# FFN pass: double-buffered scaled inner activations and a reordered Vector and Pool schedule; attention: narrower value products for the low half of the weights

A Trainium2 kernel in raw Bass, reviewed for correctness before it was run.

## The reference

~~~python
import numpy as np
import jax
import jax.numpy as jnp
def _softmax(x, axis=-1):
    return jax.nn.softmax(x, axis=axis)
def _gelu(x):
    return jax.nn.gelu(x, approximate=True)
def _silu(x):
    return jax.nn.silu(x)
def _sigmoid(x):
    return jax.nn.sigmoid(x)
def _layernorm(x, axis=-1, eps=1e-05):
    m = jnp.mean(x, axis=axis, keepdims=True)
    v = jnp.var(x, axis=axis, keepdims=True)
    return (x - m) / jnp.sqrt(v + eps)
def _scatter_add(tgt, idx, src, axis=0):
    return tgt.at[idx].add(src)
def _segment_sum(src, seg, n):
    return jax.ops.segment_sum(src, seg, n)
kernel_name = 'mk_macaron_d1_jaxref_r4_582f08'
def setup_inputs(seed: int=0):
    np.random.seed(seed)
    _w = jnp.asarray
    def _L0_attn_setup():
        import jax, jax.numpy as jnp
        import numpy as np
        B, S, HID = (2, 512, 256)
        H, DH = (16, 64)
        RAMP = 32
        NEG = -1000000000.0
        def _split_heads(x):
            b, s, _ = x.shape
            return x.reshape(b, s, H, DH).transpose(0, 2, 1, 3)
        key = jax.random.key(seed)
        ks = jax.random.split(key, 6)
        sc = 1.0 / np.sqrt(HID)
        return {'query': jax.random.normal(ks[0], (B, S, HID), dtype=jnp.float32), 'Wq': jax.random.normal(ks[1], (HID, H * DH), dtype=jnp.float32) * sc, 'Wk': jax.random.normal(ks[2], (HID, H * DH), dtype=jnp.float32) * sc, 'Wv': jax.random.normal(ks[3], (HID, H * DH), dtype=jnp.float32) * sc, 'Wo': jax.random.normal(ks[4], (H * DH, HID), dtype=jnp.float32) * sc, 'span_val': jax.random.uniform(ks[5], (1, H, 1, 1), dtype=jnp.float32, minval=0.0, maxval=0.2)}
    _L0_attn_in = _L0_attn_setup()
    def _L0_ffn_setup():
        import jax, jax.numpy as jnp
        import numpy as np
        BLOCK = 16
        _GRID = jnp.array([0.0, 0.5, 1.0, 1.5, 2.0, 3.0, 4.0, 6.0], dtype=jnp.float32)
        _MID = jnp.array([0.25, 0.75, 1.25, 1.75, 2.5, 3.5, 5.0], dtype=jnp.float32)
        def fp4_quant_dequant(x):
            shape = x.shape
            xb = x.reshape(shape[:-1] + (shape[-1] // BLOCK, BLOCK))
            scale = jnp.max(jnp.abs(xb), axis=-1, keepdims=True) / 6.0
            scale = jnp.maximum(scale, jnp.float32(1e-12))
            xn = xb / scale
            idx = jnp.searchsorted(_MID, jnp.abs(xn))
            q = _GRID[idx] * jnp.sign(xn) * scale
            return q.reshape(shape)
        def fp4_linear(x, w):
            xq = fp4_quant_dequant(x)
            wq = fp4_quant_dequant(w)
            return jnp.einsum('bsk,nk->bsn', xq, wq)
        key = jax.random.key(seed)
        k1, k2, k3, k4 = jax.random.split(key, 4)
        H, I = (256, 704)
        x = jax.random.normal(k1, (4, 1024, H), dtype=jnp.float32)
        w_gate = jax.random.normal(k2, (I, H), dtype=jnp.float32) * 0.02
        w_up = jax.random.normal(k3, (I, H), dtype=jnp.float32) * 0.02
        w_down = jax.random.normal(k4, (H, I), dtype=jnp.float32) * 0.02
        return {'x': x, 'w_gate': w_gate, 'w_up': w_up, 'w_down': w_down}
    _L0_ffn_in = _L0_ffn_setup()
    _d = {'L0_attn_query': _L0_attn_in['query'], 'L0_attn_Wq': _L0_attn_in['Wq'], 'L0_attn_Wk': _L0_attn_in['Wk'], 'L0_attn_Wv': _L0_attn_in['Wv'], 'L0_attn_Wo': _L0_attn_in['Wo'], 'L0_attn_span_val': _L0_attn_in['span_val'], 'L0_ffn_w_gate': _L0_ffn_in['w_gate'], 'L0_ffn_w_up': _L0_ffn_in['w_up'], 'L0_ffn_w_down': _L0_ffn_in['w_down']}
    _x0 = _d['L0_attn_query']
    _d['L0_attn_query'] = jax.random.normal(jax.random.fold_in(jax.random.key(seed), 1), (8, 1024, 256), dtype=_x0.dtype)
    del _x0
    return _d
def reference(L0_attn_query, L0_attn_Wq, L0_attn_Wk, L0_attn_Wv, L0_attn_Wo, L0_attn_span_val, L0_ffn_w_gate, L0_ffn_w_up, L0_ffn_w_down):
    def _L0_attn_ref(query, Wq, Wk, Wv, Wo, span_val):
        import jax, jax.numpy as jnp
        import numpy as np
        B, S, HID = (2, 512, 256)
        H, DH = (16, 64)
        RAMP = 32
        NEG = -1000000000.0
        def _split_heads(x):
            b, s, _ = x.shape
            return x.reshape(b, s, H, DH).transpose(0, 2, 1, 3)
        q = _split_heads(query @ Wq)
        k = _split_heads(query @ Wk)
        v = _split_heads(query @ Wv)
        w = jnp.einsum('bhqd,bhkd->bhqk', q, k) / DH
        s = q.shape[2]
        causal = jnp.triu(jnp.full((s, s), NEG, dtype=w.dtype), k=1)
        w = w + causal[None, None]
        w = jax.nn.softmax(w, axis=-1)
        attn_span = jnp.float32(s)
        tmpl = jnp.arange(s, dtype=jnp.float32).reshape(1, 1, 1, s)
        mask = jnp.clip((tmpl + span_val * attn_span) / (RAMP + 1), 0.0, 1.0)
        w = w * mask
        w = w / (jnp.sum(w, axis=-1, keepdims=True) + 1e-08)
        out = jnp.einsum('bhqk,bhkd->bhqd', w, v)
        out = out.transpose(0, 2, 1, 3).reshape(out.shape[0], s, H * DH)
        return out @ Wo
    def _L0_ffn_ref(x, w_gate, w_up, w_down):
        import jax, jax.numpy as jnp
        import numpy as np
        BLOCK = 16
        _GRID = jnp.array([0.0, 0.5, 1.0, 1.5, 2.0, 3.0, 4.0, 6.0], dtype=jnp.float32)
        _MID = jnp.array([0.25, 0.75, 1.25, 1.75, 2.5, 3.5, 5.0], dtype=jnp.float32)
        def fp4_quant_dequant(x):
            shape = x.shape
            xb = x.reshape(shape[:-1] + (shape[-1] // BLOCK, BLOCK))
            scale = jnp.max(jnp.abs(xb), axis=-1, keepdims=True) / 6.0
            scale = jnp.maximum(scale, jnp.float32(1e-12))
            xn = xb / scale
            idx = jnp.searchsorted(_MID, jnp.abs(xn))
            q = _GRID[idx] * jnp.sign(xn) * scale
            return q.reshape(shape)
        def fp4_linear(x, w):
            xq = fp4_quant_dequant(x)
            wq = fp4_quant_dequant(w)
            return jnp.einsum('bsk,nk->bsn', xq, wq)
        gate = fp4_linear(x, w_gate)
        y = fp4_linear(x, w_up)
        h = jax.nn.silu(gate) * y
        return fp4_linear(h, w_down)
    x = L0_attn_query
    x = x + 0.5 * _L0_ffn_ref(_layernorm(x, axis=-1), L0_ffn_w_gate, L0_ffn_w_up, L0_ffn_w_down)
    x = x + _L0_attn_ref(_layernorm(x, axis=-1), L0_attn_Wq, L0_attn_Wk, L0_attn_Wv, L0_attn_Wo, L0_attn_span_val)
    x = x + 0.5 * _L0_ffn_ref(_layernorm(x, axis=-1), L0_ffn_w_gate, L0_ffn_w_up, L0_ffn_w_down)
    return x
_drawn_inputs = setup_inputs
def setup_inputs(seed=0):
    import zlib
    import numpy as np
    out = dict(_drawn_inputs(seed))
    spreads = {}
    factors = {'L0_attn_span_val': 24.762}
    for name, (base, spread) in spreads.items():
        noise = np.random.default_rng([zlib.crc32(name.encode()), seed]).standard_normal(out[name].shape)
        drawn = base * np.exp(spread * noise) if base else spread * noise
        out[name] = jnp.asarray(drawn.astype(out[name].dtype))
    for name, factor in factors.items():
        out[name] = (out[name] * factor).astype(out[name].dtype)
    return out
~~~

## The kernel before

This version passed the check below.

Parts that the change does not touch are left out, as marked.

~~~python
from contextlib import ExitStack
import concourse.bass as bass
from concourse import mybir
F32 = mybir.dt.float32
F32R = mybir.dt.float32r
BF16 = mybir.dt.bfloat16
F16 = mybir.dt.float16
I32 = mybir.dt.int32
ALU = mybir.AluOpType
ACT = mybir.ActivationFunctionType
AX = mybir.AxisListType
P = 128
BATCH, SEQ, HID = 8, 1024, 256
HEADS, DH = 16, 64
INNER = 704
TOKENS = BATCH * SEQ
QB = 16
KT = HID // P
IT = -(-INNER // P)
IPAD = IT * P
HALF_I = INNER // 2
XB, HB = HID // QB, INNER // QB
MACROS = TOKENS // (2 * P)
UNROLL = 4
LN_EPS = 1e-5
MIN_SCALE = 1e-12
SIXTH = 1.0 / 6.0
TIE = 1.0 + 2.0 ** -22
EXP_MASK = 0x7F800000
ROUND = 1.5 * 2.0 ** 22
PAIRS = HEADS // 2
TWINS = PAIRS // 2
QT = SEQ // P
class Sems:
# ... lines 35 to 37 left out
    def __call__(self, name):
        if name not in self.known:
            self.known[name] = self.nc.alloc_semaphore(f"{self.tag}_{name}")
        return self.known[name]
    def give_back(self):
        self.nc.all_engine_barrier()
        self.nc.clear_and_free_semaphores(list(self.known.values()))
        self.nc.all_engine_barrier()
def blocks_of(ap):
    return ap.rearrange("p (b e) -> p b e", e=QB)
def per_block(scale, n):
    return scale.unsqueeze(2).broadcast_to([scale.shape[0], n, QB])
def ffn_weights(nc, ctx, args, wgt):
    sb = lambda name, shape, dt=F32: ctx.enter_context(nc.sbuf_tensor("prep_" + name, shape, dt))
# ... lines 52 to 58 left out
    ps = ctx.enter_context(nc.psum_tensor("prep_ps", [P, 4, 1024], F32))
# ... lines 60 to 67 left out
    def load(sp):
        sp.wait_ge(sem("raw_zeroed"), 3)
        for g, name in enumerate(("gate", "up")):
            full = args[name][0:(IT - 1) * P, :].rearrange("(t p) k -> p t k", p=P)
            sp.dma_start(raw[g][:, :(IT - 1) * HID].rearrange("p (t k) -> p t k", k=HID), full).then_inc(sem(f"raw{g}"), 16)
            sp.dma_start(raw[g][0:INNER - (IT - 1) * P, (IT - 1) * HID:], args[name][(IT - 1) * P:, :]).then_inc(sem(f"raw{g}"), 16)
        sp.dma_start(raw[2][:].rearrange("p (t k) -> p t k", k=INNER),
                     args["down"].rearrange("(t p) k -> p t k", p=P)).then_inc(sem("raw2"), 16)
    def on_pool(pool):
        nc.gpsimd.memset(ident[:], 0.0).then_inc(sem("ident_zeroed"), 1)
        pool.wait_ge(sem("ident_zeroed"), 1)
        nc.gpsimd.affine_select(out=ident[:], in_=ident[:], compare_op=ALU.not_equal, fill=1.0, base=0,
# ... lines 80 to 117 left out
    def on_tensor(pe):
        pe.wait_ge(sem("ident"), 1)
        for i, (g, k) in enumerate(groups):
# ... lines 121 to 123 left out
            for t in range(IT):
                at = t * HID + k * P if g < 2 else k * IPAD + t * P
                last = nc.tensor.transpose(ps[:, i % 4, t * P:(t + 1) * P], wq[g][:, at:at + P], ident[:])
            last.then_inc(sem("turned"), 1)
    def on_scalar(act, between):
# ... lines 129 to 134 left out
AHEAD_X = 3
FIRST, LAST = -4, MACROS + 3
WIDE = 2 * INNER + 2 * HID
XCOL = 2 * INNER
NB = WIDE // QB
def ffn_pass(nc, tag, src, dst, dram, wgt, reload):
    with ExitStack() as ctx:
        sb = lambda name, shape, dt=F32: ctx.enter_context(nc.sbuf_tensor(f"{tag}_{name}", shape, dt))
# ... lines 143 to 149 left out
        power = sb("power", [P, 2])
        var_eps, rstd = (sb(n, [P, 2, 2]) for n in ("var_eps", "rstd"))
        raw = sb("raw", [P, WIDE])
        unit = sb("unit", [P, WIDE])
        coarse = sb("coarse", [P, WIDE], BF16)
        total = sb("total", [P, WIDE])
        code = sb("code", [P, WIDE])
        amax, tied, recip = (sb(n, [P, NB]) for n in ("amax", "tied", "recip"))
        scale = sb("scale", [P, 2, NB])
        h_q = sb("h_q", [P, 2, IPAD])
        x_q = sb("x_q", [P, W2])
        silu = sb("silu", [P, 2, INNER])
        xT = [sb(f"xT_{part}", [P, 2, KT, W2 // KT], F32R) for part in ("hi", "lo")]
        hT = [sb(f"hT_{part}", [P, 2, IT, P], F32R) for part in ("hi", "lo")]
        ident = sb("ident", [P, P])
        minus = sb("minus", [P, P], F32R)
        gu_ps = ctx.enter_context(nc.psum_tensor(f"{tag}_gu_ps", [P, 4, 512], F32))
        xT_ps = ctx.enter_context(nc.psum_tensor(f"{tag}_xT_ps", [P, 512], F32))
        hT_ps = ctx.enter_context(nc.psum_tensor(f"{tag}_hT_ps", [P, 1024], F32))
        down_ps = ctx.enter_context(nc.psum_tensor(f"{tag}_down_ps", [P, 512], F32))
# ... lines 170 to 182 left out
        def has(m):
            return not isinstance(m, int) or 0 <= m < MACROS
        def has_set(i):
            return not isinstance(i, int) or -AHEAD_X <= i < MACROS
        def set_cols(i):
            if isinstance(i, int) and i < 0:
                return XCOL, WIDE
            return 0, (XCOL if isinstance(i, int) and i + AHEAD_X >= MACROS else WIDE)
        @block.sync
        def _(sp):
# ... lines 193 to 209 left out
            def body(i, k, r):
                if has(i) and has(i + UNROLL):
                    sp.wait_ge(sem("xn"), 2 * i + 2)
                    load_rows(i + UNROLL, k)
# ... lines 214 to 217 left out
                        load_res(done + UNROLL, (k + 1) % UNROLL)
            over_macros(sp, body)
            for m in range(LAST - 2 * UNROLL + 2, MACROS):
                store(m, m % UNROLL)
            for k in range(UNROLL):
                sp.wait_ge(sem(f"stored{k}"), 16 * (MACROS // UNROLL))
            sp.wait_ge(sem("weights"), 64)
        @block.vector
        def _(dve):
            nc.vector.memset(h_q[:, :, INNER:], 0.0).then_inc(sem("pad_zeroed"), 1)
            nc.vector.memset(power[:], -0.5).then_inc(sem("power"), 1)
            def row_stats(m, k, turn):
                x = x_rows[:, k, :]
                dve.wait_ge(sem(f"x_loaded{k}"), turn * 16 + 16)
                for j in range(2):
                    nc.vector.bn_stats(stats[:, j, :], x[:, j * HID:(j + 1) * HID]).then_inc(sem("stats"), 1)
                dve.wait_ge(sem("stats"), 2 * m + 2)
                dve.sem_inc(sem("passed"), 1)
                for j in range(2):
                    nc.vector.bn_aggr(moments[:, k % 2, j, :], stats[:, j, :]).then_inc(sem("moments"), 1)
                dve.wait_ge(sem("moments"), 2 * m + 2)
                nc.vector.tensor_scalar(var_eps[:, k % 2], moments[:, k % 2, :, 1], LN_EPS, None, ALU.add).then_inc(sem("var_eps"), 1)
            def row_norm(m, k):
                dve.wait_ge(sem("rstd"), m + 1)
                for j in range(2):
                    nc.vector.tensor_scalar(raw[:, XCOL + j * HID:XCOL + (j + 1) * HID], x_rows[:, k, j * HID:(j + 1) * HID],
                                            moments[:, k % 2, j, 0:1], rstd[:, k % 2, j:j + 1], ALU.subtract, ALU.mult).then_inc(sem("xn"), 1)
            def inner(m, j):
                t = 2 * m + j
                if j == 0:
                    dve.wait_ge(sem("unit"), m + AHEAD_X)
                dve.wait_ge(sem("silu"), t + 1)
                dve.wait_ge(sem("up_done"), t + 1)
                nc.vector.tensor_tensor(halves(raw[:, j * INNER:(j + 1) * INNER]), halves(silu[:, j, :]), up_cols, ALU.mult).then_inc(sem("h"), 1)
            def to_units(i, par):
                a, b = set_cols(i)
                blk = slice(a // QB, b // QB)
                if has(i):
                    dve.wait_ge(sem("h"), 2 * i + 2)
                if has(i + AHEAD_X):
                    dve.wait_ge(sem("xn"), 2 * (i + AHEAD_X) + 2)
                nc.vector.tensor_reduce(amax[:, blk], blocks_of(raw[:, a:b]), AX.X, ALU.max, apply_absolute_value=True).then_inc(sem("amax"), 1)
                dve.wait_ge(sem("amax"), i + AHEAD_X + 1)
                nc.vector.tensor_scalar(tied[:, blk], amax[:, blk], SIXTH * TIE, MIN_SCALE * TIE, ALU.mult, ALU.max).then_inc(sem("tied"), 1)
                nc.vector.tensor_scalar(scale[:, par, blk], amax[:, blk], SIXTH, MIN_SCALE, ALU.mult, ALU.max).then_inc(sem("scale"), 1)
                dve.wait_ge(sem("tied"), i + AHEAD_X + 1)
                nc.vector.reciprocal(recip[:, blk], tied[:, blk]).then_inc(sem("recip"), 1)
                dve.wait_ge(sem("recip"), i + AHEAD_X + 1)
                nc.vector.tensor_tensor(blocks_of(unit[:, a:b]), blocks_of(raw[:, a:b]), per_block(recip[:, blk], (b - a) // QB),
                                        ALU.mult).then_inc(sem("unit"), 1)
            def to_codes(i):
                a, b = set_cols(i)
                dve.wait_ge(sem("coarse"), i + AHEAD_X + 1)
                nc.vector.scalar_tensor_tensor(out=total[:, a:b], in0=coarse[:, a:b], scalar=ROUND, in1=unit[:, a:b],
                                               op0=ALU.max, op1=ALU.subtract).then_inc(sem("total"), 1)
                if has(i - 1):
                    dve.wait_ge(sem("h_q"), 2 * i)
                if has(i + AHEAD_X - 1):
                    dve.wait_ge(sem("x_q"), i + AHEAD_X)
                dve.wait_ge(sem("total"), i + AHEAD_X + 1)
                nc.vector.scalar_tensor_tensor(out=code[:, a:b], in0=coarse[:, a:b], scalar=ROUND, in1=total[:, a:b],
                                               op0=ALU.max, op1=ALU.subtract).then_inc(sem("code"), 1)
            def residual(m, k, turn):
                dve.wait_ge(sem("down_done"), 2 * m + 2)
                dve.wait_ge(sem(f"res_loaded{k}"), turn * 16 + 16)
                if has(m - UNROLL):
                    dve.wait_ge(sem(f"stored{k}"), turn * 16)
                nc.vector.scalar_tensor_tensor(out=x_out[:, k, :], in0=down_ps[:], scalar=0.5, in1=x_res[:, k, :],
                                               op0=ALU.mult, op1=ALU.add).then_inc(sem("residual_done"), 1)
            def body(i, k, r):
                if has(i + 4):
                    row_stats(i + 4, k, r + 1)
                if has(i):
                    inner(i, 0)
                if has(i + 3):
                    row_norm(i + 3, (k + 3) % UNROLL)
                if has_set(i - 1):
                    to_codes(i - 1)
                if has(i):
                    inner(i, 1)
                if has(i - 3):
                    residual(i - 3, (k + 1) % UNROLL, r - 1 + (k + 1) // UNROLL)
                if has_set(i):
                    to_units(i, k % 2)
            over_macros(dve, body)
        @block.gpsimd
        def _(pool):
            nc.gpsimd.memset(ident[:], 0.0).then_inc(sem("ident_zeroed"), 1)
            pool.wait_ge(sem("ident_zeroed"), 1)
            nc.gpsimd.affine_select(out=ident[:], in_=ident[:], compare_op=ALU.not_equal, fill=1.0, base=0,
                                    pattern=[[-1, P]], channel_multiplier=1).then_inc(sem("ident"), 1)
            pool.wait_ge(sem("power"), 1)
            def root(m, par):
                pool.wait_ge(sem("var_eps"), m + 1)
                nc.gpsimd.tensor_tensor(rstd[:, par], var_eps[:, par], power[:], ALU.pow).then_inc(sem("rstd"), 1)
            def scale_rows(m, par):
                pool.wait_ge(sem("code"), m + 1)
                pool.wait_ge(sem("scale"), m + 1)
                if has(m - 1):
                    pool.wait_ge(sem("x_turned"), m)
                nc.gpsimd.tensor_tensor(blocks_of(x_q[:]), blocks_of(code[:, XCOL:]), per_block(scale[:, par, XCOL // QB:], 2 * XB),
                                        ALU.mult).then_inc(sem("x_q"), 1)
            def scale_inner(m, j, par):
                pool.wait_ge(sem("code"), m + AHEAD_X + 1)
                pool.wait_ge(sem("scale"), m + AHEAD_X + 1)
                if has(m - 1):
                    pool.wait_ge(sem("h_turned"), 2 * m + j - 1)
                nc.gpsimd.tensor_tensor(blocks_of(h_q[:, j, :INNER]), blocks_of(code[:, j * INNER:(j + 1) * INNER]),
                                        per_block(scale[:, par, j * HB:(j + 1) * HB], HB), ALU.mult).then_inc(sem("h_q"), 1)
            def body(i, k, r):
                if has(i + 4):
                    root(i + 4, k % 2)
                if has(i - 1):
                    for j in range(2):
                        scale_inner(i - 1, j, (k + 1) % 2)
                if has(i + 2):
                    scale_rows(i + 2, (k + 1) % 2)
            over_macros(pool, body)
        @block.scalar
        def _(act):
            act.wait_ge(sem("ident"), 1)
            nc.scalar.activation(minus[:], ident[:], ACT.Copy, scale=-1.0).then_inc(sem("minus"), 1)
            def coarsen(i):
                a, b = set_cols(i)
                act.wait_ge(sem("unit"), i + AHEAD_X + 1)
                nc.scalar.activation(coarse[:, a:b], unit[:, a:b], ACT.Abs, scale=2.0 ** 22).then_inc(sem("coarse"), 1)
            def out_rows(m, part, par):
                act.wait_ge(sem(("x_turned", "x_rest")[part]), m + 1)
                if has(m - 2) and part == 0:
                    act.wait_ge(sem("up_done"), 2 * m - 2)
                nc.scalar.activation(xT[part][:, par].rearrange("p k n -> p (k n)"), xT_ps[:], ACT.Copy).then_inc(sem(("xT_hi", "xT_lo")[part]), 1)
            def out_inner(m, j, part):
                t = 2 * m + j
                act.wait_ge(sem(("h_turned", "h_rest")[part]), t + 1)
                if has(m - 1) and part == 0:
                    act.wait_ge(sem("down_done"), t - 1)
                nc.scalar.activation(hT[part][:, j].rearrange("p k n -> p (k n)"), hT_ps[:, :IPAD], ACT.Copy).then_inc(sem(("hT_hi", "hT_lo")[part]), 1)
            def silu_of(m, j):
                act.wait_ge(sem("gate_done"), 2 * m + j + 1)
# ... lines 357 to 359 left out
            def body(i, k, r):
                if has_set(i - 1):
                    coarsen(i - 1)
                if has(i + 1):
# ... lines 364 to 377 left out
            over_macros(act, body)
        @block.tensor
        def _(pe):
            def turn(out, data, first, last):
                return nc.tensor.matmul(out, data, ident[:], start=first, stop=last, is_transpose=True, skip_group_check=True)
            def turn_rows(m):
                pe.wait_ge(sem("x_q"), m + 1)
                if has(m - 1):
                    pe.wait_ge(sem("xT_lo"), m)
                for n, (kt, j) in enumerate((kt, j) for kt in range(KT) for j in range(2)):
                    last = turn(xT_ps[:, n * P:(n + 1) * P], x_q[:, j * HID + kt * P:j * HID + (kt + 1) * P], n == 0, False)
                last.then_inc(sem("x_turned"), 1)
            def rest_rows(m, par):
                pe.wait_ge(sem("xT_hi"), m + 1)
                nc.tensor.matmul(xT_ps[:], minus[:], xT[0][:, par].rearrange("p k n -> p (k n)"), start=False, stop=True,
                                 skip_group_check=True).then_inc(sem("x_rest"), 1)
            def turn_inner(m, j):
                pe.wait_ge(sem("h_q"), 2 * m + j + 1)
                if j or has(m - 1):
                    pe.wait_ge(sem("hT_lo"), 2 * m + j)
                for kt in range(IT):
                    last = turn(hT_ps[:, kt * P:(kt + 1) * P], h_q[:, j, kt * P:(kt + 1) * P], kt % 4 == 0, False)
                last.then_inc(sem("h_turned"), 1)
            def rest_inner(m, j):
                pe.wait_ge(sem("hT_hi"), 2 * m + j + 1)
                for a, b in ((0, 4), (4, IT)):
                    last = nc.tensor.matmul(hT_ps[:, a * P:b * P], minus[:], hT[0][:, j, a:b].rearrange("p k n -> p (k n)"),
                                            start=False, stop=True, skip_group_check=True)
                last.then_inc(sem("h_rest"), 1)
            def product(m, j, par, half):
                passes = [(kt, a, b) for kt in range(KT) for a, b in ((0, 0), (0, 1), (1, 0))]
                for n, (kt, a, b) in enumerate(passes):
                    for c in (2 * half, 2 * half + 1):
                        last = nc.tensor.matmul(gu_ps[:, c, 0:HALF_I], xT[a][:, par, kt, j * P:(j + 1) * P],
                                                gu[b][:, kt, c * HALF_I:(c + 1) * HALF_I],
                                                start=n == 0, stop=n == len(passes) - 1)
                last.then_inc(sem(("gate_done", "up_done")[half]), 1)
# ... lines 415 to 424 left out
            def down_product(m, j):
                pe.wait_ge(sem("hT_lo"), 2 * m + j + 1)
                if j == 0 and has(m - 1):
                    pe.wait_ge(sem("residual_done"), m)
                passes = [(kt, a, b) for kt in range(IT) for a, b in ((0, 0), (0, 1), (1, 0))]
                for n, (kt, a, b) in enumerate(passes):
                    last = nc.tensor.matmul(down_ps[:, j * HID:(j + 1) * HID], hT[a][:, j, kt, :], down[b][:, kt, :],
                                            start=n == 0, stop=n == len(passes) - 1)
                last.then_inc(sem("down_done"), 1)
            def body(i, k, r):
                if has(i + 1):
                    turn_rows(i + 1)
                if has(i - 2):
                    turn_inner(i - 2, 0)
                if has(i):
                    up(i, 1, k % 2)
                if has(i + 1):
                    rest_rows(i + 1, (k + 1) % 2)
                if has(i - 2):
                    rest_inner(i - 2, 0)
                if has(i - 3):
                    down_product(i - 3, 1)
                if has(i + 1):
                    gate(i + 1, 0, (k + 1) % 2)
                if has(i - 2):
                    turn_inner(i - 2, 1)
                if has(i + 1):
                    up(i + 1, 0, (k + 1) % 2)
                if has(i - 2):
                    rest_inner(i - 2, 1)
                if has(i + 1):
                    gate(i + 1, 1, (k + 1) % 2)
                if has(i - 2):
                    down_product(i - 2, 0)
            pe.wait_ge(sem("minus"), 1)
            pe.wait_ge(sem("pad_zeroed"), 1)
            if reload:
                pe.wait_ge(sem("weights"), 64)
            over_macros(pe, body)
NEG = -1e9
SPAN_RAMP = 33.0
SUM_EPS = 1e-8
PSCALE = 2.0 ** 14
VCOLS = 2 * (DH + 1)
CHUNK = 512
GROUP = CHUNK // P
ORDER = (7, 0, 5, 1, 6, 3, 4, 2)
UNITS = [(a, j) for a in range(2) for j in ORDER]
GROUPS = [(n, k0, min(GROUP, j + 1 - k0)) for n, (a, j) in enumerate(UNITS) for k0 in range(0, j + 1, GROUP)]
NORM = (7, 8)
SLOTS = (0, 2, 4, 6, 8, 10, 11, 13, 15, 17, 19, 20, 21, 22)
FRESH_SLOTS = (0, 1, 3, 4, 5, 7, 8, 10, 11, 12, 14, 15, 16, 18, 20, 21, 22, 23)
NU, NG = len(UNITS), len(GROUPS)
LAST_GROUP = {n: i for i, (n, _, _) in enumerate(GROUPS)}
LAG = 3
EBUF = 6
# ... lines 481 to 486 left out
def pair_steps(before, after, fresh, values):
# ... lines 488 to 492 left out
    if not fresh:
        pieces += v[:2] if values and after else [None] * 2
    pieces += turn_o + wo if before else [None] * 6
    if not fresh:
        pieces += v[2:] if values and after else [None] * 2
    slots = {i: [] for i in range(NG)}
    for i, piece in zip(FRESH_SLOTS if fresh else SLOTS, pieces, strict=True):
# ... lines 500 to 506 left out
    for n in range(NU):
        more = n + 2 < NU or after
        unit = ((n + 2) % NU, (n + 2) // NU)
        if more:
            steps.append(("scores",) + unit)
# ... lines 512 to 545 left out
START_PIECES = [("x_turn", c) for c in range(4)] + [("q", 0), ("q", 1), ("k", 0), ("k", 1)] + [("v", c) for c in range(4)]
OUT_PIECES = [("o_turn", 0), ("o_turn", 1), ("wo", 0), ("wo", 1), ("wo", 2), ("wo", 3)]
PIECES = ("x_turn", "q", "k", "v", "o_turn", "wo")
AHEAD = {"exp_done": 2, "eT_lo": 2, "value_done": NG + 1, "o_copied": 1, "wo_added": 5, "v_cols": 2, "turned": NG,
         "o_sum": 1}
def attention_weights(nc, ctx, args, dram, keep):
    sb = lambda name, shape, dt=F32: ctx.enter_context(nc.sbuf_tensor("pa_" + name, shape, dt))
# ... lines 553 to 570 left out
    def store(sp):
        for order, i in enumerate((2, 0, 1, 3)):
            sp.wait_ge(sem("lo"), order + 1)
            for part in range(2):
                t = parts[order % 2][part][:].bitcast(F32)
                if i < 3:
                    for kt in range(KT):
# ... lines 578 to 581 left out
                        else:
                            sp.dma_start(dram["wv"][0:TWINS, :, part, kt, :].rearrange("r p c -> p r c"),
                                         cols.rearrange("p (r c) -> p r c", c=2 * P)).then_inc(sem(f"kept{order}"), 16)
                            sp.dma_start(dram["wv"][TWINS, :, part, kt, :], cols[:, :2 * P]).then_inc(sem(f"kept{order}"), 16)
                else:
                    sp.dma_start(dram["wo"][:, :, part, :].rearrange("r p n -> p r n"),
# ... lines 588 to 591 left out
    def on_pool(pool):
        nc.gpsimd.iota(index[:], [[P, QT]], base=0, channel_multiplier=1).then_inc(sem("index"), 1)
        pool.wait_ge(sem("big"), 1)
        nc.gpsimd.partition_all_reduce(biggest[:], big[:], P, bass.bass_isa.ReduceOp.max).then_inc(sem("biggest"), 1)
        for order, i in enumerate((2, 0, 1, 3)):
            pool.wait_ge(sem("hi"), order + 1)
            if order >= 2:
                pool.wait_ge(sem(f"kept{order - 2}"), 128 if order == 2 else 64)
            hi, lo = parts[order % 2]
            nc.gpsimd.tensor_tensor(lo[:], raw[i][:], hi[:].bitcast(F32), ALU.subtract).then_inc(sem("lo"), 1)
    def on_scalar(act, first):
        for order, i in list(enumerate((2, 0, 1, 3)))[2 * first:2 * first + 2]:
# ... lines 604 to 662 left out
def attention(nc, src, dst, dram, keep):
    with ExitStack() as ctx:
        sb = lambda name, shape, dt=F32: ctx.enter_context(nc.sbuf_tensor("at_" + name, shape, dt))
        pb = lambda name, shape, dt=F32: ctx.enter_context(nc.psum_tensor("at_" + name, shape, dt))
# ... lines 667 to 713 left out
        def _(sp):
# ... lines 715 to 721 left out
            def place(g, par):
                for n, tiles in (("q", [(q_st, 0, 0), (q_st, 1, 1)]), ("k", [(kh_st, 0, 0), (kh_st, 0, 1), (kl_st, 1, 0), (kl_st, 1, 1)])):
                    sp.wait_ge(sem(f"{n}_lo"), 2 * g + 2)
                    for st, part, half in tiles:
                        for a in range(2):
                            sp.dma_start(st[par][a][half * DH:(half + 1) * DH, :].bitcast(F32),
                                         side[n][part][a * DH:(a + 1) * DH, :].bitcast(F32)).then_inc(sem(f"{n}_placed{par}"), 16)
            def start():
                load_x(0)
# ... lines 731 to 766 left out
        def _(pool):
            for name, t in (("ident", ident), ("ident_b", ident_b)):
                nc.gpsimd.memset(t[:], 0.0).then_inc(sem("zeroed"), 1)
            nc.gpsimd.memset(causal[:], 0.0).then_inc(sem("zeroed"), 1)
            pool.wait_ge(sem("zeroed"), 3)
            for t in (ident, ident_b):
# ... lines 773 to 777 left out
            pool.sem_inc(sem("v_cols"), AHEAD["v_cols"])
            def root(n):
                pool.wait_ge(sem("var_eps"), n)
                nc.gpsimd.tensor_tensor(rstd[:], var_eps[:], power[:], ALU.pow).then_inc(sem("rstd"), 1)
            def masks(g, r):
                if g is not None:
                    pool.wait_ge(sem("v_masked"), g * 2)
                    pool.sem_inc(sem("passed_pool"), 1)
                nc.gpsimd.tensor_copy(twin_mask[:], keep["mask"][:, :, bass.ds(r * 2, 4)]).then_inc(sem("twin_mask"), 2)
            def values(g, r, par):
                vc = v_cols[par]
                pool.wait_ge(sem("value_done"), g * NG - NG + AHEAD["value_done"])
                pool.sem_inc(sem("passed_pool"), 1)
                nc.gpsimd.tensor_copy(vc[:, :, :, DH], keep["mask_hi"][:, :, bass.ds(r * 2, 2)]).then_inc(sem("v_edge"), 1)
                nc.gpsimd.tensor_copy(vc[:, :, :, 2 * DH + 1], keep["mask_lo"][:, :, bass.ds(r * 2, 2)]).then_inc(sem("v_edge"), 1)
                for c in range(2):
                    pool.wait_ge(sem("v_masked"), 2 * g + (2 * c + 2 - 2 * par))
                    pool.sem_inc(sem("passed_pool"), 1)
                    rows = slice(c * (QT // 2), (c + 1) * (QT // 2))
                    vm = v_masked[:, rows, 2 * par:2 * par + 2, :]
                    nc.gpsimd.tensor_copy(vc[:, rows, :, 0:DH], vm).then_inc(sem("v_hi"), 1)
                    pool.wait_ge(sem("v_hi"), 2 * g + (c + 1))
                    nc.gpsimd.tensor_tensor(vc[:, rows, :, DH + 1:2 * DH + 1], vm, vc[:, rows, :, 0:DH], ALU.subtract).then_inc(sem("v_cols"), 1)
            def outputs(g):
                pool.wait_ge(sem("o_copied"), g * NU + (NU + AHEAD["o_copied"]))
                nc.gpsimd.tensor_tensor(o_sum[:], o_raw[:, :, :DH + 1], o_raw[:, :, DH + 1:], ALU.add).then_inc(sem("o_sum"), 1)
                pool.wait_ge(sem("rden"), g + 1)
                nc.gpsimd.tensor_tensor(o_norm[:].rearrange("p j a d -> p a j d"), o_sum[:, :, :DH].rearrange("p (a j) d -> p a j d", a=2),
# ... lines 806 to 824 left out
        def _(pe):
# ... lines 826 to 883 left out
            def scores(n, g, par):
# ... lines 885 to 889 left out
                chunks = score_chunks(j)
                for ci, (col, k0, w) in enumerate(chunks):
                    lastc = ci == len(chunks) - 1
                    out = s_ps[n % 2][:, col:col + w]
                    qs = q_st[par][a][:, j * P:(j + 1) * P]
                    nc.tensor.matmul(out, qs, kh_st[par][a][:, k0:k0 + w], start=True, stop=False)
                    last = nc.tensor.matmul(out, qs, kl_st[par][a][:, k0:k0 + w], start=False, stop=not lastc)
                    if lastc:
                        diag = col + j * P - k0
                        last = nc.tensor.matmul(s_ps[n % 2][:, diag:diag + P], ident_b[:], causal[:], start=False, stop=True)
                last.then_inc(sem("scores_done"), 1)
            def turn(i, g):
                n, k0, count = GROUPS[i]
                if k0 == 0:
                    pe.wait_ge(sem("exp_done"), g * NU + (n + 1 + AHEAD["exp_done"]))
                pe.wait_ge(sem("eT_lo"), g * NG + (i - 1 + AHEAD["eT_lo"]))
                for b in range(count):
                    last = nc.tensor.transpose(t_ps[i % 2][:, b * P:(b + 1) * P], e_rows[:, n % 4, (k0 + b) * P:(k0 + b + 1) * P], ident[:])
                last.then_inc(sem("turned"), 1)
            def value(i, g, par):
                n, k0, count = GROUPS[i]
                a, j = UNITS[n]
                pe.wait_ge(sem("eT_lo"), g * NG + (i + 1 + AHEAD["eT_lo"]))
                if i == 0:
                    pe.wait_ge(sem("v_cols"), 2 * g + (2 + AHEAD["v_cols"]))
                if k0 == 0:
                    pe.wait_ge(sem("o_copied"), g * NU + (n + AHEAD["o_copied"]))
                for b in range(count):
                    for s in range(2):
                        last = nc.tensor.matmul(o_ps[:, :VCOLS], eT[s][:, i % EBUF, b * P:(b + 1) * P], v_cols[par][:, k0 + b, a, :],
                                                start=k0 + b == 0 and s == 0, stop=k0 + b == j and s == 1)
                last.then_inc(sem("value_done"), 1)
            def start():
                out = []
                for n, (kind, c) in enumerate(START_PIECES):
                    if n == 4:
                        pe.wait_ge(sem("xT_lo"), 4)
                    out.append(piece(kind, c, 0, 0, 0, 1, out[n - 4] if n >= 4 else ("consts", 3), start_ps[n % 4]))
                scores(0, 0, 0)
                scores(1, 0, 0)
            def pair(b, r, par, before, after, fresh, twin):
# ... lines 931 to 934 left out
                for kind, i, dg in pair_steps(before, after, fresh, par == 1):
                    if kind == "scores":
                        scores(i, g + dg, par ^ dg)
                    elif kind == "turn":
                        turn(i, g)
                    elif kind == "value":
                        value(i, g + dg, par ^ (dg & 1))
# ... lines 942 to 955 left out
        def _(act):
# ... lines 957 to 976 left out
            def turn_hi(i, g):
                n, k0, count = GROUPS[i]
                act.wait_ge(sem("turned"), g * NG + (i + 1 + AHEAD["turned"]))
                act.wait_ge(sem("value_done"), g * NG + (i - EBUF + 1 + AHEAD["value_done"]))
                nc.scalar.activation(eT[0][:, i % EBUF, :count * P], t_ps[i % 2][:, :count * P], ACT.Copy, scale=PSCALE).then_inc(sem("eT_hi"), 1)
            def copy_out(n, g):
                a, j = UNITS[n]
                act.wait_ge(sem("value_done"), g * NG + (LAST_GROUP[n] + 1 + AHEAD["value_done"]))
                if n == 0:
                    act.wait_ge(sem("o_sum"), g + AHEAD["o_sum"])
                nc.scalar.activation(o_raw[:, a * QT + j, :], o_ps[:, :VCOLS], ACT.Copy).then_inc(sem("o_copied"), 1)
            def start():
                for n, (kind, c) in enumerate(START_PIECES):
# ... lines 990 to 1012 left out
        def _(dve):
# ... lines 1014 to 1017 left out
            def piece(kind, c, g, gp, bank=side_ps):
# ... lines 1019 to 1022 left out
                elif kind == "v":
                    dve.wait_ge(sem("v_done"), 2 * g + (c + 1))
                    dve.wait_ge(sem("twin_mask"), g + 2)
                    dve.wait_ge(sem("v_cols"), 2 * g + AHEAD["v_cols"])
                    tiles = slice(2 * c, 2 * c + 2)
                    nc.vector.tensor_tensor(v_masked[:, tiles].rearrange("p t a d -> p (t a) d"), bank[:].rearrange("p (r d) -> p r d", d=DH),
# ... lines 1029 to 1046 left out
            def turn_lo(i, g):
                n, k0, count = GROUPS[i]
                dve.wait_ge(sem("eT_hi"), g * NG + (i + 1))
                nc.vector.scalar_tensor_tensor(out=eT[1][:, i % EBUF, :count * P], in0=t_ps[i % 2][:, :count * P], scalar=PSCALE,
                                               in1=eT[0][:, i % EBUF, :count * P], op0=ALU.mult, op1=ALU.subtract).then_inc(sem("eT_lo"), 1)
            def normalise(step, g, par):
                if step == 0:
# ... lines 1054 to 1079 left out
            def pair(b, r, par, before, after, fresh, twin):
                g = b * PAIRS + r
                if before:
                    dve.wait_ge(sem("acc_loaded"), b * 16 + (0 if isinstance(r, int) and r == 0 else 16))
                for kind, i, dg in pair_steps(before, after, fresh, par == 1):
                    if kind == "norm_x":
# ... lines 1086 to 1105 left out
def macaron(nc, args, out, phases=("ffn1", "attn", "ffn2")):
    dram = {
        "gu": [nc.dram_tensor(f"gu_{part}", (P, KT, 2 * INNER), F32, kind="Internal").ap() for part in ("hi", "lo")],
        "down": [nc.dram_tensor(f"down_{part}", (P, IT, HID), F32, kind="Internal").ap() for part in ("hi", "lo")],
    }
    dram["qk"] = nc.dram_tensor("w_qk_split", (PAIRS, P, 2, 2, KT, P), F32, kind="Internal").ap()
    dram["wv"] = nc.dram_tensor("w_v_split", (TWINS + 1, P, 2, KT, 2 * P), F32, kind="Internal").ap()
    dram["wo"] = nc.dram_tensor("w_out_split", (PAIRS, P, 2, HID), F32, kind="Internal").ap()
    rows = [nc.dram_tensor(f"rows{i}", (TOKENS, HID), F32, kind="Internal").ap() for i in range(2)]
    x = args["x"].rearrange("b s k -> (b s) k")
    y = out.rearrange("b s k -> (b s) k")
    with ExitStack() as ctx:
        keep = {
            "mask": ctx.enter_context(nc.sbuf_tensor("keep_mask", [P, QT, HEADS], F32)),
            "mask_hi": ctx.enter_context(nc.sbuf_tensor("keep_mask_hi", [P, QT, HEADS], F16)),
            "mask_lo": ctx.enter_context(nc.sbuf_tensor("keep_mask_lo", [P, QT, HEADS], F16)),
        }
        src = x
        for n, phase in enumerate(phases):
# ... lines 1125 to 1127 left out
            else:
                with ExitStack() as weights:
                    wgt = {
                        "gu": [weights.enter_context(nc.sbuf_tensor(f"{phase}_w_gu_{part}", [P, KT, 2 * INNER], F32R)) for part in ("hi", "lo")],
                        "down": [weights.enter_context(nc.sbuf_tensor(f"{phase}_w_down_{part}", [P, IT, HID], F32R)) for part in ("hi", "lo")],
# ... lines 1133 to 1137 left out
_INS = {"x": "L0_attn_query", "wq": "L0_attn_Wq", "wk": "L0_attn_Wk", "wv": "L0_attn_Wv", "wo": "L0_attn_Wo",
        "span": "L0_attn_span_val", "gate": "L0_ffn_w_gate", "up": "L0_ffn_w_up", "down": "L0_ffn_w_down"}
def kernel(**inputs):
# ... lines 1141 to 1146 left out
    for short, name in _INS.items():
        a = _np.ascontiguousarray(inputs[name])
        arrays[f"in_{name}_dram"] = a
        args[short] = nc.dram_tensor(f"in_{name}_dram", a.shape, _mybir.dt.from_np(a.dtype), kind="ExternalInput").ap()
    out = nc.dram_tensor("out_dram", (BATCH, SEQ, HID), F32, kind="ExternalOutput").ap()
# ... lines 1152 to 1155 left out
~~~

## The change

The FFN pipeline should stall less. `h_q` gets a second buffer by macro parity, so Pool can scale one macro's inner activations while TensorE is still turning the previous macro's. On the Vector engine the block maximum is split from the rest of the quantiser, and the row statistics fill the gap between them; Pool takes its scaling work before the reciprocal root. In attention, the low half of the exponentials is multiplied only by the high half of the values, since low times low falls below the working precision.

~~~diff
--- before.py
+++ after.py
@@ -155,9 +155,9 @@
         total = sb("total", [P, WIDE])
         code = sb("code", [P, WIDE])
         amax, tied, recip = (sb(n, [P, NB]) for n in ("amax", "tied", "recip"))
         scale = sb("scale", [P, 2, NB])
-        h_q = sb("h_q", [P, 2, IPAD])
+        h_q = sb("h_q", [P, 2, 2, IPAD])
         x_q = sb("x_q", [P, W2])
         silu = sb("silu", [P, 2, INNER])
         xT = [sb(f"xT_{part}", [P, 2, KT, W2 // KT], F32R) for part in ("hi", "lo")]
         hT = [sb(f"hT_{part}", [P, 2, IT, P], F32R) for part in ("hi", "lo")]
@@ -223,9 +223,9 @@
                 sp.wait_ge(sem(f"stored{k}"), 16 * (MACROS // UNROLL))
             sp.wait_ge(sem("weights"), 64)
         @block.vector
         def _(dve):
-            nc.vector.memset(h_q[:, :, INNER:], 0.0).then_inc(sem("pad_zeroed"), 1)
+            nc.vector.memset(h_q[:, :, :, INNER:], 0.0).then_inc(sem("pad_zeroed"), 1)
             nc.vector.memset(power[:], -0.5).then_inc(sem("power"), 1)
             def row_stats(m, k, turn):
                 x = x_rows[:, k, :]
                 dve.wait_ge(sem(f"x_loaded{k}"), turn * 16 + 16)
@@ -237,8 +237,10 @@
                     nc.vector.bn_aggr(moments[:, k % 2, j, :], stats[:, j, :]).then_inc(sem("moments"), 1)
                 dve.wait_ge(sem("moments"), 2 * m + 2)
                 nc.vector.tensor_scalar(var_eps[:, k % 2], moments[:, k % 2, :, 1], LN_EPS, None, ALU.add).then_inc(sem("var_eps"), 1)
             def row_norm(m, k):
+                if isinstance(m, int) and 1 <= m <= AHEAD_X:
+                    dve.wait_ge(sem("unit"), m)
                 dve.wait_ge(sem("rstd"), m + 1)
                 for j in range(2):
                     nc.vector.tensor_scalar(raw[:, XCOL + j * HID:XCOL + (j + 1) * HID], x_rows[:, k, j * HID:(j + 1) * HID],
                                             moments[:, k % 2, j, 0:1], rstd[:, k % 2, j:j + 1], ALU.subtract, ALU.mult).then_inc(sem("xn"), 1)
@@ -248,16 +250,19 @@
                     dve.wait_ge(sem("unit"), m + AHEAD_X)
                 dve.wait_ge(sem("silu"), t + 1)
                 dve.wait_ge(sem("up_done"), t + 1)
                 nc.vector.tensor_tensor(halves(raw[:, j * INNER:(j + 1) * INNER]), halves(silu[:, j, :]), up_cols, ALU.mult).then_inc(sem("h"), 1)
-            def to_units(i, par):
+            def block_max(i):
                 a, b = set_cols(i)
                 blk = slice(a // QB, b // QB)
                 if has(i):
                     dve.wait_ge(sem("h"), 2 * i + 2)
                 if has(i + AHEAD_X):
                     dve.wait_ge(sem("xn"), 2 * (i + AHEAD_X) + 2)
                 nc.vector.tensor_reduce(amax[:, blk], blocks_of(raw[:, a:b]), AX.X, ALU.max, apply_absolute_value=True).then_inc(sem("amax"), 1)
+            def to_units(i, par):
+                a, b = set_cols(i)
+                blk = slice(a // QB, b // QB)
                 dve.wait_ge(sem("amax"), i + AHEAD_X + 1)
                 nc.vector.tensor_scalar(tied[:, blk], amax[:, blk], SIXTH * TIE, MIN_SCALE * TIE, ALU.mult, ALU.max).then_inc(sem("tied"), 1)
                 nc.vector.tensor_scalar(scale[:, par, blk], amax[:, blk], SIXTH, MIN_SCALE, ALU.mult, ALU.max).then_inc(sem("scale"), 1)
                 dve.wait_ge(sem("tied"), i + AHEAD_X + 1)
@@ -284,10 +289,8 @@
                     dve.wait_ge(sem(f"stored{k}"), turn * 16)
                 nc.vector.scalar_tensor_tensor(out=x_out[:, k, :], in0=down_ps[:], scalar=0.5, in1=x_res[:, k, :],
                                                op0=ALU.mult, op1=ALU.add).then_inc(sem("residual_done"), 1)
             def body(i, k, r):
-                if has(i + 4):
-                    row_stats(i + 4, k, r + 1)
                 if has(i):
                     inner(i, 0)
                 if has(i + 3):
                     row_norm(i + 3, (k + 3) % UNROLL)
@@ -296,8 +299,12 @@
                 if has(i):
                     inner(i, 1)
                 if has(i - 3):
                     residual(i - 3, (k + 1) % UNROLL, r - 1 + (k + 1) // UNROLL)
+                if has_set(i):
+                    block_max(i)
+                if has(i + 4):
+                    row_stats(i + 4, k, r + 1)
                 if has_set(i):
                     to_units(i, k % 2)
             over_macros(dve, body)
         @block.gpsimd
@@ -319,20 +326,20 @@
                                         ALU.mult).then_inc(sem("x_q"), 1)
             def scale_inner(m, j, par):
                 pool.wait_ge(sem("code"), m + AHEAD_X + 1)
                 pool.wait_ge(sem("scale"), m + AHEAD_X + 1)
-                if has(m - 1):
-                    pool.wait_ge(sem("h_turned"), 2 * m + j - 1)
-                nc.gpsimd.tensor_tensor(blocks_of(h_q[:, j, :INNER]), blocks_of(code[:, j * INNER:(j + 1) * INNER]),
+                if has(m - 2):
+                    pool.wait_ge(sem("h_turned"), 2 * m + j - 3)
+                nc.gpsimd.tensor_tensor(blocks_of(h_q[:, par, j, :INNER]), blocks_of(code[:, j * INNER:(j + 1) * INNER]),
                                         per_block(scale[:, par, j * HB:(j + 1) * HB], HB), ALU.mult).then_inc(sem("h_q"), 1)
             def body(i, k, r):
-                if has(i + 4):
-                    root(i + 4, k % 2)
                 if has(i - 1):
                     for j in range(2):
                         scale_inner(i - 1, j, (k + 1) % 2)
                 if has(i + 2):
                     scale_rows(i + 2, (k + 1) % 2)
+                if has(i + 4):
+                    root(i + 4, k % 2)
             over_macros(pool, body)
         @block.scalar
         def _(act):
             act.wait_ge(sem("ident"), 1)
@@ -390,14 +397,14 @@
             def rest_rows(m, par):
                 pe.wait_ge(sem("xT_hi"), m + 1)
                 nc.tensor.matmul(xT_ps[:], minus[:], xT[0][:, par].rearrange("p k n -> p (k n)"), start=False, stop=True,
                                  skip_group_check=True).then_inc(sem("x_rest"), 1)
-            def turn_inner(m, j):
+            def turn_inner(m, j, par):
                 pe.wait_ge(sem("h_q"), 2 * m + j + 1)
                 if j or has(m - 1):
                     pe.wait_ge(sem("hT_lo"), 2 * m + j)
                 for kt in range(IT):
-                    last = turn(hT_ps[:, kt * P:(kt + 1) * P], h_q[:, j, kt * P:(kt + 1) * P], kt % 4 == 0, False)
+                    last = turn(hT_ps[:, kt * P:(kt + 1) * P], h_q[:, par, j, kt * P:(kt + 1) * P], kt % 4 == 0, False)
                 last.then_inc(sem("h_turned"), 1)
             def rest_inner(m, j):
                 pe.wait_ge(sem("hT_hi"), 2 * m + j + 1)
                 for a, b in ((0, 4), (4, IT)):
@@ -434,9 +441,9 @@
             def body(i, k, r):
                 if has(i + 1):
                     turn_rows(i + 1)
                 if has(i - 2):
-                    turn_inner(i - 2, 0)
+                    turn_inner(i - 2, 0, k % 2)
                 if has(i):
                     up(i, 1, k % 2)
                 if has(i + 1):
                     rest_rows(i + 1, (k + 1) % 2)
@@ -446,9 +453,9 @@
                     down_product(i - 3, 1)
                 if has(i + 1):
                     gate(i + 1, 0, (k + 1) % 2)
                 if has(i - 2):
-                    turn_inner(i - 2, 1)
+                    turn_inner(i - 2, 1, k % 2)
                 if has(i + 1):
                     up(i + 1, 0, (k + 1) % 2)
                 if has(i - 2):
                     rest_inner(i - 2, 1)
@@ -465,8 +472,9 @@
 SPAN_RAMP = 33.0
 SUM_EPS = 1e-8
 PSCALE = 2.0 ** 14
 VCOLS = 2 * (DH + 1)
+VPART = (VCOLS, DH + 1)
 CHUNK = 512
 GROUP = CHUNK // P
 ORDER = (7, 0, 5, 1, 6, 3, 4, 2)
 UNITS = [(a, j) for a in range(2) for j in ORDER]
@@ -915,9 +923,9 @@
                 if k0 == 0:
                     pe.wait_ge(sem("o_copied"), g * NU + (n + AHEAD["o_copied"]))
                 for b in range(count):
                     for s in range(2):
-                        last = nc.tensor.matmul(o_ps[:, :VCOLS], eT[s][:, i % EBUF, b * P:(b + 1) * P], v_cols[par][:, k0 + b, a, :],
+                        last = nc.tensor.matmul(o_ps[:, :VPART[s]], eT[s][:, i % EBUF, b * P:(b + 1) * P], v_cols[par][:, k0 + b, a, :VPART[s]],
                                                 start=k0 + b == 0 and s == 0, stop=k0 + b == j and s == 1)
                 last.then_inc(sem("value_done"), 1)
             def start():
                 out = []
~~~

## The check

The check is the build for the chip, then a run in the instruction-level simulator with its race detector on. The run must end, and the outputs must be finite and agree with the reference within bounds. The ways it can end:

A. it passes
B. a data race: two accesses to the same memory (SBUF, PSUM or DRAM) that nothing orders, a PSUM bank conflict among them
C. a semaphore race: a wait that different increments can meet, or an increment or clear that is not ordered with a wait and can change what the wait sees
D. deadlock or hang: instructions wait on each other for ever, whether the build finds the cycle, the simulator stops, or the run times out
E. NaN or inf turns up in an output or on the way
F. wrong values: finite, but they differ from the reference by more than the check allows
G. a read of memory that was never written or still holds another tile's data, or an access out of bounds
H. the build refuses the kernel: no space, an operand or instruction that the hardware rules do not allow, or a check of the builder such as low-precision accumulation
I. the chip stops the program with an error

## The review, before the run

**h_q buffers.** Pool writes `h_q[:, par, j, :INNER]` for m = i-1 with par `(k+1)%2`. TensorE reads m = i-2 with par `k%2`. Since k equals i mod 4, both are m mod 2, and the unroll of four keeps parity across loop trips.

`turn_inner(m, j)` brings `h_turned` to 2m+j+1. The reuse wait 2m+j-3 equals 2(m-2)+j+1, exactly the last reader of that slot. In the rolled loop `has` is always true, but the loop already runs stages such as `residual(i-3)` unconditionally, so m-2 is not negative there.

The pad memset `h_q[:, :, :, INNER:]` covers all four rows, and TensorE waits `pad_zeroed`. The extra cost is 6 KiB per partition. The FFN tiles and weights come to roughly 135 KiB, which fits.

**raw, after row_stats moved.** `row_norm` overwrites columns that the previous `unit` product reads. For i >= 0, `inner(i, 0)` waits `unit` at i+3, the count left by `to_units(i-1)`. In the prologue no `inner` runs, and the waits of the old leading `row_stats` are gone.

The new `dve.wait_ge(sem("unit"), m)` fills that gap. Row_norm(1), at i = -2, needs count 1 from `to_units(-3)`; m = 2 and 3 need 2 and 3. This matches. The same waits protect `amax`, `recip` and `total` from early overwrite.

**Split quantiser.** `block_max` keeps the `h` and `xn` waits. `to_units` recomputes `a, b, blk` and waits `amax` before reading it. `row_stats` touches none of these buffers.

**moments, var_eps, rstd.** All go by parity. `row_norm(m-2)` runs in iteration m-5, and `block_max` then waits its `xn`; `row_stats(m)` runs in iteration m-4. So `root(m)`, gated on `var_eps` m+1, cannot overwrite an `rstd` still being read. `row_norm(m-2)` waited on `rstd`, so Pool had already read that `var_eps`. `stats` is single, but each `row_stats` waits `moments` before it leaves.

**scale and code.** `to_codes(i)` still waits `h_q` 2i and `x_q` i+3, which end the Pool reads before `to_units(i+1)` rewrites that `scale` parity.

**Deadlock.** Pool's `root(i+4)` now sits behind `scale_rows(i+2)`, which needs `turn_rows(i+1)`, the first work of TensorE's iteration i. Vector wants that `rstd` in iteration i+1, after `inner(i+1, 0)`, which already needs TensorE's `up(i+1, 0)` from iteration i. No new cycle appears. In the prologue, root(2) follows scale_rows(0), which needs code 1 from Vector's own iteration -2, before `row_stats(2)`. The load for `row_stats(i+4)` depends on `xn` from iteration i-3.

**Value product.** `VPART = (130, 65)`. Columns 0..64 hold the high values and mask, 65..129 the low ones. The low weights `eT[1]` therefore add high values into the high columns, and `o_sum` still adds the two halves.

The first matmul of a unit starts all 130 columns, so every later write accumulates onto set bits. The Trainium skill's PSUM page says the stop flag changes nothing on hardware.

**Least trusted place.** The closing `stop=True` covers only 65 of 130 columns, and a group check in the builder or simulator might object. `scores` does the same in the version that passed: its last chunk ends with a `stop=True` on one P-wide diagonal piece, with no `skip_group_check`, and that chunk's `kl` product has `stop=False`. The general formula for `diag` implies chunks wider than P.

**Numerics.** The dropped term is about 2^-22 or less relative, if the halves are fp16 as `mask_hi` and `mask_lo` are. That is near fp32 rounding, and any additional FP4 code flips should be few.

Chances: A 88, B 4, C 1, D 2, E 0.5, F 2, G 0.5, H 1.5, I 0.5.

Forecast: A

## The result

The version passed the check. It also gave the right result on a Trainium2 chip.

## An earlier try

An earlier version of this change failed with a data race:

~~~text
RaceCondition: Single-core race (core 0)
WRITE(ffn1_raw) without proper synchronization with prior op READ(ffn1_raw) which is DVE instruction #80, but this WRITE is only synchronized with DVE instructions through #79.
Prior Instruction I-604 : DVE TensorTensor wait:S[ffn1_recip]>=1 out=[dt.float32@ffn1_unit_set+1408:[[1920, 128], [1, 512]]] in=[dt.float32@ffn1_raw_set+1408:[[1920, 128], [1, 512]], dt.float32@ffn1_recip_set+88:[[120, 128], [1, 32], [0, 16]]] op=AluOpType.mult  update:S[ffn1_unit]++1
Current Instruction I-606 : DVE TensorScalarPtr wait:S[ffn1_rstd]>=2 out=[dt.float32@ffn1_raw_set+1408:[[1920, 128], [1, 256]]] in=[dt.float32@ffn1_x_rows_set+512:[[2048, 128], [1, 256]], dt.float32@ffn1_moments_set+4:[[8, 128], [1, 1]], dt.float32@ffn1_rstd_set+2:[[4, 128], [1, 1]]] op0=AluOpType.subtract reverse0=False op1=AluOpType.mult reverse1=False apply_transpose=False is_tensor_scalar_addr=False is_scalar_tensor_tensor=False is_tensor_tensor_scan=False negate_second_output=False  update:S[ffn1_xn]++1
~~~

From that version to this one:

~~~diff
--- before.py
+++ after.py
@@ -232,18 +232,20 @@
                 for j in range(2):
                     nc.vector.bn_stats(stats[:, j, :], x[:, j * HID:(j + 1) * HID]).then_inc(sem("stats"), 1)
                 dve.wait_ge(sem("stats"), 2 * m + 2)
                 dve.sem_inc(sem("passed"), 1)
                 for j in range(2):
                     nc.vector.bn_aggr(moments[:, k % 2, j, :], stats[:, j, :]).then_inc(sem("moments"), 1)
                 dve.wait_ge(sem("moments"), 2 * m + 2)
                 nc.vector.tensor_scalar(var_eps[:, k % 2], moments[:, k % 2, :, 1], LN_EPS, None, ALU.add).then_inc(sem("var_eps"), 1)
             def row_norm(m, k):
+                if isinstance(m, int) and 1 <= m <= AHEAD_X:
+                    dve.wait_ge(sem("unit"), m)
                 dve.wait_ge(sem("rstd"), m + 1)
                 for j in range(2):
                     nc.vector.tensor_scalar(raw[:, XCOL + j * HID:XCOL + (j + 1) * HID], x_rows[:, k, j * HID:(j + 1) * HID],
                                             moments[:, k % 2, j, 0:1], rstd[:, k % 2, j:j + 1], ALU.subtract, ALU.mult).then_inc(sem("xn"), 1)
             def inner(m, j):
                 t = 2 * m + j
                 if j == 0:
                     dve.wait_ge(sem("unit"), m + AHEAD_X)
                 dve.wait_ge(sem("silu"), t + 1)
~~~

## Which parts matter

Each of these was run through the same check:

- the change without its part at lines 159 to 227 (from `h_q = sb("h_q", [P, 2, IPAD])`) of the kernel before: was refused by the build ("IndexError: too many indices for AP: access pattern is 3-dimensional, but 4 were indexed /   line 342, in _: over_macros(pool, body) /   line 177, in over_macros: body(i, i % UNROLL, i // UNROLL)")
- the change without its part at lines 323 to 394 (from `if has(m - 1):`) of the kernel before: was refused by the build ("IndexError: slice (None, Some(704), None) for dimension 2 is out of range [0, 2] for [128, 2, 2, 768] /   line 342, in _: over_macros(pool, body) /   line 177, in over_macros: body(i, i % UNROLL, i // UNROLL)")

## Why

The earlier try settles the most fragile place. Moving `row_stats(i + 4, ...)` to a place late in the Vector body, between `block_max` and `to_units`, kept every computation but removed an ordering that nobody had written down.

In the version that passed before, `row_stats` came first in the Vector body. Its `dve.wait_ge(sem("stats"), 2 * m + 2)` waited on instructions queued after the previous `to_units`. On an in-order engine that also covered the product that reads `raw`. After the move, `row_stats` runs before `to_units`, so its waits no longer cover that product.

The tool message fits the count. `row_norm` waits `rstd` at m + 1, so `wait:S[ffn1_rstd]>=2` is `row_norm(1)`, called at i = -2. The prior operation waits `ffn1_recip` at 1, so it belongs to `to_units(-3)`. The Vector engine had waited for `recip`, which fits "through #79", but not for the product, #80, which still reads `raw`. The wait on `rstd` does not help: `root(1)` depends on a `var_eps` written before that product.

The added `dve.wait_ge(sem("unit"), m)` closes it. `to_units(-3)` brings `unit` to 1, which m = 1 needs; m = 2 needs 2, left by `to_units(-2)`. From i = 0 on, `inner(i, 0)` runs before `row_norm(i + 3)` and waits `unit` at i + 3, so a rolled loop, where `isinstance(m, int)` is false, is covered too. At i = 0 both waits ask for 3. A guard that began at m = 2 would leave the reported race open (not run).

`h_q` now has two slots. Pool writes macro i - 1 at `(k + 1) % 2` and TensorE reads macro i - 2 at `k % 2`; both are macro parity. The slot's last reader is `turn_inner(m - 2, j)`, which leaves `h_turned` at 2(m - 2) + j + 1 = 2m + j - 3, exactly the count in `pool.wait_ge(sem("h_turned"), 2 * m + j - 3)`. A count two lower would name `turn_inner(m - 3, j)`, which reads the other slot. The wait on `code` also follows the right reader, because `to_codes(m)` waits `coarse`, and ScalarE runs `coarsen(m)` after `out_inner(m - 2, 1, 0)`, which waits `h_turned` of `turn_inner(m - 2, 1)`; whether the lower count would race was not run. The memset `h_q[:, :, :, INNER:]` fills columns 704 to 767 of both slots.

The two runs with a part left out show only that the shape and its indices must change together. Both were refused with an IndexError, so neither tests the wait count or the Pool order.

`moments`, `var_eps` and `rstd` hold because `block_max` waits the `xn` of `row_norm(m - 2)` in iteration m - 5, one iteration before `row_stats(m)`. The run ended, so Pool's later `root` closes no cycle.

In attention, `VPART = (VCOLS, DH + 1)` lets the s = 0 matmul start all 130 columns, and each s = 1 matmul adds only to columns 0 to 64. With the widths swapped, the high exponentials would miss the low values, a larger error (not run). Neither the build nor the simulator refused the narrower final `stop`.

The evidence does not settle how much the dropped term moves the output, nor how close to the bounds it comes. The attention change, the Pool reorder and the wait count were not run apart from the rest.

## On a chip

This version also gave the right result on a Trainium2 chip, so the agreement is not only the simulator's. One correct run does not show that every timing is safe; the ordering rests on the waits counted in the code. None of the measurements shown cover a Vector write following an unwaited Vector read, so whether the earlier try's race would corrupt data on a chip is open.

## The review in hindsight

The review was right. The step that decided it was asking what the moved `row_stats` had been ordering: "the waits of the old leading `row_stats` are gone", followed by the count that Row_norm(1) at i = -2 needs `unit` at 1 from `to_units(-3)`. Those are the two operations that the earlier try's race message names.

It also counted the `h_q` reuse wait to its exact reader instead of accepting the looser number, and it found a precedent in `scores` for the place it trusted least, the `stop=True` on part of the columns. That place passed.

One small imprecision: it lists m = 3 among the waits that fill the prologue gap. `row_norm(3)` runs at i = 0, where `inner(0, 0)` already waits `unit` at 3, so only m = 1 and 2 need the new line.

## What to carry to other kernels

When a block of work is moved within one engine's loop, list which earlier instructions its semaphore waits also covered, because a later reuse of a buffer may have depended on them. Check the prologue trips separately: a wait that lives in a stage not yet active there protects nothing. When a buffer gains a slot, recount the reuse wait to the last reader of that same slot, and change the shape, the padding fill and every index together.
